# Scalar engine's ring production: first turn of each layer peeled out of the hardware loop, with its own set of halo waits

A Trainium2 kernel in raw Bass, reviewed for correctness before it was run.

## The reference

~~~python
import numpy as np
import jax
import jax.numpy as jnp
def _softmax(x, axis=-1):
    return jax.nn.softmax(x, axis=axis)
def _gelu(x):
    return jax.nn.gelu(x, approximate=True)
def _silu(x):
    return jax.nn.silu(x)
def _sigmoid(x):
    return jax.nn.sigmoid(x)
def _layernorm(x, axis=-1, eps=1e-5):
    m = jnp.mean(x, axis=axis, keepdims=True)
    v = jnp.var(x, axis=axis, keepdims=True)
    return (x - m) / jnp.sqrt(v + eps)
def _scatter_add(tgt, idx, src, axis=0):
    return tgt.at[idx].add(src)
def _segment_sum(src, seg, n):
    return jax.ops.segment_sum(src, seg, n)
kernel_name = 'mk_conv_preact_d4_conv_nchw32_7b67e4'
def setup_inputs(seed: int = 0):
    np.random.seed(seed)
    _w = jnp.asarray
    def _rec_inputs():
        import jax
        import jax.numpy as jnp
        _gk = jax.random.key(seed)
        x = -0.0001329 + 0.9999 * jax.random.normal(jax.random.fold_in(_gk, 1), (8, 32, 384, 384), jnp.float32)
        return x
    x = _rec_inputs()
    def _L0_conv_setup():
        import jax, jax.numpy as jnp
        import numpy as np
        from jax import lax
        B, C, H, W = (16, 32, 384, 384)
        NK = 32
        K = 3
        HID = 128
        key = jax.random.key(seed)
        ks = jax.random.split(key, 5)
        x = jax.random.normal(ks[0], (B, C, H, W), dtype=jnp.float32)
        w1 = jax.random.normal(ks[1], (C, HID), dtype=jnp.float32) * (1.0 / np.sqrt(C))
        b1 = jnp.zeros((HID,), dtype=jnp.float32)
        w2 = jax.random.normal(ks[2], (HID, NK * K * K), dtype=jnp.float32) * (1.0 / np.sqrt(HID))
        b2 = jnp.zeros((NK * K * K,), dtype=jnp.float32)
        return {'x': x, 'w1': w1, 'b1': b1, 'w2': w2, 'b2': b2}
    _L0_conv_all = _L0_conv_setup()
    _L0_conv_in = {k: v for k, v in _L0_conv_all.items() if k in ('w1', 'b1', 'w2', 'b2', )}
    del _L0_conv_all
    def _L1_conv_setup():
        import jax, jax.numpy as jnp
        import numpy as np
        from jax import lax
        def ste_sign(t):
            return t + lax.stop_gradient(jnp.sign(t) - t)
        key = jax.random.key(seed)
        kx, kw = jax.random.split(key)
        x = jax.random.normal(kx, (8, 32, 384, 384), dtype=jnp.float32)
        W = jax.random.normal(kw, (32, 32, 3, 3), dtype=jnp.float32)
        return {'x': x, 'W': W}
    _L1_conv_all = _L1_conv_setup()
    _L1_conv_in = {k: v for k, v in _L1_conv_all.items() if k in ('W', )}
    del _L1_conv_all
    def _L2_conv_setup():
        import jax, jax.numpy as jnp
        import numpy as np
        from jax import lax
        B, C, H, W = (16, 32, 384, 384)
        NK = 32
        K = 3
        HID = 128
        key = jax.random.key(seed)
        ks = jax.random.split(key, 5)
        x = jax.random.normal(ks[0], (B, C, H, W), dtype=jnp.float32)
        w1 = jax.random.normal(ks[1], (C, HID), dtype=jnp.float32) * (1.0 / np.sqrt(C))
        b1 = jnp.zeros((HID,), dtype=jnp.float32)
        w2 = jax.random.normal(ks[2], (HID, NK * K * K), dtype=jnp.float32) * (1.0 / np.sqrt(HID))
        b2 = jnp.zeros((NK * K * K,), dtype=jnp.float32)
        return {'x': x, 'w1': w1, 'b1': b1, 'w2': w2, 'b2': b2}
    _L2_conv_all = _L2_conv_setup()
    _L2_conv_in = {k: v for k, v in _L2_conv_all.items() if k in ('w1', 'b1', 'w2', 'b2', )}
    del _L2_conv_all
    def _L3_conv_setup():
        import jax, jax.numpy as jnp
        import numpy as np
        from jax import lax
        B, C, H, W = (16, 32, 384, 384)
        NK = 32
        K = 3
        HID = 128
        key = jax.random.key(seed)
        ks = jax.random.split(key, 5)
        x = jax.random.normal(ks[0], (B, C, H, W), dtype=jnp.float32)
        w1 = jax.random.normal(ks[1], (C, HID), dtype=jnp.float32) * (1.0 / np.sqrt(C))
        b1 = jnp.zeros((HID,), dtype=jnp.float32)
        w2 = jax.random.normal(ks[2], (HID, NK * K * K), dtype=jnp.float32) * (1.0 / np.sqrt(HID))
        b2 = jnp.zeros((NK * K * K,), dtype=jnp.float32)
        return {'x': x, 'w1': w1, 'b1': b1, 'w2': w2, 'b2': b2}
    _L3_conv_all = _L3_conv_setup()
    _L3_conv_in = {k: v for k, v in _L3_conv_all.items() if k in ('w1', 'b1', 'w2', 'b2', )}
    del _L3_conv_all
    return {
        "x": x,
        "L0_conv_w1": _L0_conv_in["w1"],
        "L0_conv_b1": _L0_conv_in["b1"],
        "L0_conv_w2": _L0_conv_in["w2"],
        "L0_conv_b2": _L0_conv_in["b2"],
        "L1_conv_W": _L1_conv_in["W"],
        "L2_conv_w1": _L2_conv_in["w1"],
        "L2_conv_b1": _L2_conv_in["b1"],
        "L2_conv_w2": _L2_conv_in["w2"],
        "L2_conv_b2": _L2_conv_in["b2"],
        "L3_conv_w1": _L3_conv_in["w1"],
        "L3_conv_b1": _L3_conv_in["b1"],
        "L3_conv_w2": _L3_conv_in["w2"],
        "L3_conv_b2": _L3_conv_in["b2"],
    }
def reference(x, L0_conv_w1, L0_conv_b1, L0_conv_w2, L0_conv_b2, L1_conv_W, L2_conv_w1, L2_conv_b1, L2_conv_w2, L2_conv_b2, L3_conv_w1, L3_conv_b1, L3_conv_w2, L3_conv_b2):
    import jax
    import jax.numpy as jnp
    def _L0_conv_ref(x, w1, b1, w2, b2):
        import jax, jax.numpy as jnp
        import numpy as np
        from jax import lax
        B, C, H, W = (16, 32, 384, 384)
        NK = 32
        K = 3
        HID = 128
        b, c, h, w = x.shape
        pooled = x.mean(axis=(2, 3))
        hdn = jax.nn.relu(pooled @ w1 + b1)
        kernels = (hdn @ w2 + b2).reshape(b, NK, K, K)
        xg = x[:, :NK].reshape(1, b * NK, h, w)
        wgt = kernels.reshape(b * NK, 1, K, K)
        pad = K // 2
        out = lax.conv_general_dilated(xg, wgt, window_strides=(1, 1), padding=[(pad, pad), (pad, pad)], feature_group_count=b * NK, dimension_numbers=('NCHW', 'OIHW', 'NCHW'))
        return out.reshape(b, NK, h, w)
    def _L1_conv_ref(x, W):
        import jax, jax.numpy as jnp
        import numpy as np
        from jax import lax
        def ste_sign(t):
            return t + lax.stop_gradient(jnp.sign(t) - t)
        xb = ste_sign(x)
        wb = ste_sign(W)
        out = lax.conv_general_dilated(xb, wb, window_strides=(1, 1), padding=[(1, 1), (1, 1)], dimension_numbers=('NCHW', 'OIHW', 'NCHW'))
        return out
    def _L2_conv_ref(x, w1, b1, w2, b2):
        import jax, jax.numpy as jnp
        import numpy as np
        from jax import lax
        B, C, H, W = (16, 32, 384, 384)
        NK = 32
        K = 3
        HID = 128
        b, c, h, w = x.shape
        pooled = x.mean(axis=(2, 3))
        hdn = jax.nn.relu(pooled @ w1 + b1)
        kernels = (hdn @ w2 + b2).reshape(b, NK, K, K)
        xg = x[:, :NK].reshape(1, b * NK, h, w)
        wgt = kernels.reshape(b * NK, 1, K, K)
        pad = K // 2
        out = lax.conv_general_dilated(xg, wgt, window_strides=(1, 1), padding=[(pad, pad), (pad, pad)], feature_group_count=b * NK, dimension_numbers=('NCHW', 'OIHW', 'NCHW'))
        return out.reshape(b, NK, h, w)
    def _L3_conv_ref(x, w1, b1, w2, b2):
        import jax, jax.numpy as jnp
        import numpy as np
        from jax import lax
        B, C, H, W = (16, 32, 384, 384)
        NK = 32
        K = 3
        HID = 128
        b, c, h, w = x.shape
        pooled = x.mean(axis=(2, 3))
        hdn = jax.nn.relu(pooled @ w1 + b1)
        kernels = (hdn @ w2 + b2).reshape(b, NK, K, K)
        xg = x[:, :NK].reshape(1, b * NK, h, w)
        wgt = kernels.reshape(b * NK, 1, K, K)
        pad = K // 2
        out = lax.conv_general_dilated(xg, wgt, window_strides=(1, 1), padding=[(pad, pad), (pad, pad)], feature_group_count=b * NK, dimension_numbers=('NCHW', 'OIHW', 'NCHW'))
        return out.reshape(b, NK, h, w)
    def _gn(v, G=16, eps=1e-5):
        B_, C_, H_, W_ = v.shape
        g = v.reshape(B_, G, C_ // G, H_, W_)
        m = jnp.mean(g, axis=(2, 3, 4), keepdims=True)
        s = jnp.var(g, axis=(2, 3, 4), keepdims=True)
        return ((g - m) / jnp.sqrt(s + eps)).reshape(v.shape)
    def _ln_c(v, eps=1e-6):
        m = jnp.mean(v, axis=1, keepdims=True)
        s = jnp.var(v, axis=1, keepdims=True)
        return (v - m) / jnp.sqrt(s + eps)
    def _ln_t(v, eps=1e-5):
        m = jnp.mean(v, axis=-1, keepdims=True)
        s = jnp.var(v, axis=-1, keepdims=True)
        return (v - m) / jnp.sqrt(s + eps)
    def _to_tokens(v):
        B_, C_, H_, W_ = v.shape
        return v.reshape(B_, C_, H_ * W_).transpose(0, 2, 1)
    def _from_tokens(t, like):
        B_, C_, H_, W_ = like.shape
        return t.transpose(0, 2, 1).reshape(B_, C_, H_, W_)
    x = x + _L0_conv_ref(_gn(x), L0_conv_w1, L0_conv_b1, L0_conv_w2, L0_conv_b2)
    x = x + _L1_conv_ref(_gn(x), L1_conv_W)
    x = x + _L2_conv_ref(_gn(x), L2_conv_w1, L2_conv_b1, L2_conv_w2, L2_conv_b2)
    x = x + _L3_conv_ref(_gn(x), L3_conv_w1, L3_conv_b1, L3_conv_w2, L3_conv_b2)
    return x
_drawn_inputs = setup_inputs
def setup_inputs(seed=0):
    import zlib
    import numpy as np
    out = dict(_drawn_inputs(seed))
    spreads = {'L0_conv_b1': (0.0, 0.1),
     'L0_conv_b2': (0.0, 0.1),
     'L2_conv_b1': (0.0, 0.736),
     'L2_conv_b2': (0.0, 0.497),
     'L3_conv_b1': (0.0, 0.712),
     'L3_conv_b2': (0.0, 0.469)}
    factors = {'L2_conv_w1': 64.0, 'L2_conv_w2': 4.727, 'L3_conv_w1': 64.0, 'L3_conv_w2': 4.706}
    for name, (base, spread) in spreads.items():
        noise = np.random.default_rng([zlib.crc32(name.encode()), seed]).standard_normal(out[name].shape)
        drawn = base * np.exp(spread * noise) if base else spread * noise
        out[name] = jnp.asarray(drawn.astype(out[name].dtype))
    for name, factor in factors.items():
        out[name] = (out[name] * factor).astype(out[name].dtype)
    return out
~~~

## The kernel before

This version passed the check below.

Parts that the change does not touch are left out, as marked.

~~~python
from contextlib import ExitStack
import numpy as np
import concourse.bass as bass
from concourse import mybir
from concourse.alu_op_type import AluOpType as ALU
ACT = mybir.ActivationFunctionType
AX = mybir.AxisListType
F32 = mybir.dt.float32
F16 = mybir.dt.float16
B, C, H, W = 8, 32, 384, 384
HID = 128
TAPS = 9
S = 2
R = 4
CH = 16
P = S * CH * R
HV = C // CH
G = H // R
WS = W // S
DG = 4
BG = 2
BANKS = DG // BG
NB = BG * WS
DUOS = G // DG
SLOTS = 4
HALO_SLOTS = 2
TURNS = DUOS // SLOTS
RG = SLOTS * DG
WP = WS + 2
LAYERS = 4
DENSE = 1
DEPTHWISE = [0, 2, 3]
GN_EPS = 1e-5
X_SCALE = 64.0
W_SCALE = 1024.0
STORE_LAG = 4
LOAD_LAG = 5
AHEAD = TURNS
AHEAD_LAYER = 2
CHUNKS = AHEAD * BANKS * HV
AHEAD_LAG = 4
AHEAD_STAT_LAG = 1
STAT_LAG = 4
EDGE_COPIES = 6
WRAP_COPIES = 3
IDLE_COLUMNS = 128
IDLE_PRODUCTS_STATS = 35
IDLE_PRODUCTS_POOLED = 30
IDLE_PRODUCTS_WEIGHTS = 55
IDLE_PRODUCTS_SIGNS = 35
CENTER, SIDES, EDGES = range(3)
def shape_constants():
# ... lines 53 to 57 left out
    for q in p:
        for s_out in range(S):
            for r_out in range(R):
                def enter(kind, y, x):
                    dy, dx = y - r_out, x - s_out
                    if abs(dy) <= 1 and abs(dx) <= 1:
                        use[q, kind, s_out, r_out, dy + 1, dx + 1] = 1.0
                enter(CENTER, row[q], parity[q])
# ... lines 66 to 73 left out
C_SAME = P
C_USE = C_SAME + CH
C_ALL = C_USE + 3 * S * R * TAPS
def halo_value(s, layer, j, k):
    per_turn = EDGE_COPIES * SLOTS // HALO_SLOTS
    upto = EDGE_COPIES * (k // HALO_SLOTS + 1)
    return (s * (LAYERS * TURNS * per_turn) + j * per_turn + (layer * TURNS * per_turn + upto + per_turn)) * 16
def wrap_value(s, layer, j):
    return (s * (LAYERS * TURNS) + j + (layer * TURNS + 1)) * (WRAP_COPIES * 16)
class Step:
    def __init__(self, j, k, i):
        self.j, self.k, self.i = j, k, i
    def lagged(self, lag):
        if self.i is not None and not 0 <= self.i - lag < DUOS:
            return None
        return self.j + (self.k - lag) // SLOTS, (self.k - lag) % SLOTS
def steps(eng, lag, peeled_end=0, drain=True):
    peeled = -(-lag // SLOTS)
    for i in range(peeled * SLOTS):
        yield Step(i // SLOTS, i % SLOTS, i)
    with eng.Fori(peeled, TURNS - peeled_end) as j:
        for k in range(SLOTS):
            yield Step(j, k, None)
    for i in range((TURNS - peeled_end) * SLOTS, DUOS + (lag if drain else 0)):
        yield Step(i // SLOTS, i % SLOTS, i)
def for_samples(eng, body):
    with eng.Fori(0, B - 1) as s:
        body(s, False)
    body(B - 1, True)
def conv_preact_kernel(nc, x, w1, b1, w2, b2, w_dense, consts, out):
    ctx = ExitStack()
    with ctx:
        def sb(name, shape, dt):
            return ctx.enter_context(nc.sbuf_tensor(name, shape, dt))
        def sem(name):
            return ctx.enter_context(nc.semaphore(name))
        y = sb("y", [P, HV, G, WS], F32)
        ring = sb("ring", [P, 2, HV, RG, WP], F16)
        halo = sb("halo", [P, HALO_SLOTS, 2, HV, DG, WP], F16)
        zero_row = sb("zero_row", [S * CH, 2, HV, WP], F16)
        xn = sb("xn", [P, HV, DG * WS], F32)
# ... lines 115 to 142 left out
        acc = ctx.enter_context(nc.psum_tensor("acc", [P, 2, HV, BANKS, 512], F32))
# ... lines 144 to 155 left out
        def replicas():
            for s in range(S):
                for r in range(R):
                    first = s * CH * R + r
                    yield slice(first, first + (CH - 1) * R + 1, R)
        params_in = sem("params_in")
        dense_in = [sem(f"dense_in{v}") for v in range(HV)]
# ... lines 163 to 185 left out
        low_ready = [sem(f"low_ready{h}") for h in range(HV)]
        halo_copied = [sem(f"halo_copied{k}") for k in range(HALO_SLOTS)]
        acc_full = [[sem(f"acc_full{k}{h}") for h in range(HV)] for k in range(SLOTS)]
        halo_wrapped = {0: sem("halo_wrapped_above"), SLOTS - 1: sem("halo_wrapped_below")}
# ... lines 190 to 200 left out
        def slot_uses(s, layer, j):
            return s * (LAYERS * TURNS) + j + (layer * TURNS + 1)
        def seen_count(s, layer, j):
            return s * (LAYERS * (TURNS - 1)) + j + (layer * (TURNS - 1) + 1)
        def acc_uses(s, layer, j, k):
            return s * (LAYERS * DUOS // 2) + j * (SLOTS // 2) + (layer * DUOS // 2 + k // 2 + 1)
        def chunks_before(s, j, k):
            return s * CHUNKS + j * SLOTS + k
        def duo_rows(j, k):
            return y[:, :, bass.ds(j * RG + k * DG, DG), :]
        def wait_halo_free(eng, s, layer, j, k):
            before = (k - HALO_SLOTS) % SLOTS
            eng.wait_ge(ring_released[before], slot_uses(s, layer, j) + (0 if k < HALO_SLOTS else 1))
            settle(eng)
        def copy_edge(eng, layer, k, below, g, ng, src):
            done = halo_wrapped[k] if (below, g, ng) in ((0, 0, 1), (1, DG - 1, 1)) else halo_copied[k % HALO_SLOTS]
            tile = halo[:, k % HALO_SLOTS].rearrange("p a v g w -> p (a v) (g w)")
            held = ring[:].rearrange("p a v g w -> p (a v) (g w)")
            zeros = zero_row[:].rearrange("p a v w -> p (a v) w")
            nv = HV if layer == DENSE else 2 * HV
            row = 0 if below else R - 1
            for part0, n, place, shift in ((0, S * CH, below, 0), (0, CH, 2 + below, -1), (CH, CH, 2 + below, 1)):
                size = ng * WP - abs(shift)
                at = slice(part0 * R + place, (part0 + n - 1) * R + place + 1, R)
                from_at = slice(part0 * R + row, (part0 + n - 1) * R + row + 1, R)
                d0, s0 = max(shift, 0), max(-shift, 0)
                dst = tile[at, 0:nv, g * WP + d0:g * WP + d0 + size]
                if src is None:
                    from_ = zeros[0:n, 0:nv, s0:s0 + size]
                else:
                    from_ = held[from_at, 0:nv, src * WP + s0:src * WP + s0 + size]
                eng.dma_start(dst, from_).then_inc(done, 16)
        block = ctx.enter_context(nc.Block())
        @block.sync
        def _(sp):
            def load(s, j, k):
                sp.dma_start(duo_rows(j, k), x[s, :, :, bass.ds(j * RG + k * DG, DG), :]).then_inc(loaded[k], 16)
            for i in range(SLOTS):
                load(0, 0, i)
            with sp.Fori(1, TURNS) as j:
                for k in range(SLOTS):
                    sp.wait_ge(loaded[k], j * 16)
                    load(0, j, k)
            def copy_halo(s, layer, j, k):
                wait_halo_free(sp, s, layer, j, k)
                for below in (0, 1):
                    g0, ng = (1, DG - 1) if not below and k == 0 else (0, DG - (below and k == SLOTS - 1))
                    copy_edge(sp, layer, k, below, g0, ng, k * DG + g0 + (1 if below else -1))
            def sample(s, last):
                for layer in range(LAYERS):
                    final = layer == LAYERS - 1
                    looks_ahead = layer == AHEAD_LAYER and not last
                    lag = AHEAD_LAG if looks_ahead else 1 if not final else STORE_LAG if last else LOAD_LAG
                    for step in steps(sp, lag):
                        made = step.lagged(0)
                        if made:
                            if layer == DENSE:
                                for h in range(HV):
                                    sp.wait_ge(high_ready[h], duo_count(s, layer, *made) + 1)
                                    settle(sp)
                            else:
                                for h in range(HV):
                                    sp.wait_ge(low_ready[h], split_count(s, layer, *made) + 1)
                                    settle(sp)
                        target = step.lagged(1)
                        if target:
                            copy_halo(s, layer, *target)
                        chunk = step.lagged(AHEAD_LAG) if looks_ahead else None
                        if chunk:
                            j, k = chunk
                            sp.wait_ge(ahead_used, chunks_before(s, j, k) + 1)
                            settle(sp)
                            first = (DUOS - AHEAD) * DG + j * DG + (k // HV) * BG
                            sp.dma_start(ahead[:], x[s + 1, :, k % HV, bass.ds(first, BG), :]
                                         .rearrange("p g w -> p (g w)")).then_inc(ahead_in, 16)
                        done = step.lagged(STORE_LAG) if final else None
                        if done:
                            j, k = done
                            for h in range(HV):
                                sp.wait_ge(acc_free[k % 2][h], acc_uses(s, layer, j, k) + 1)
                                settle(sp)
                            sp.dma_start(out[s, :, :, bass.ds(j * RG + k * DG, DG), :], duo_rows(j, k))\
                                .then_inc(stored[k], 16)
                        gone = step.lagged(LOAD_LAG) if final and not last else None
                        if gone:
                            j, k = gone
                            sp.wait_ge(stored[k], (s * TURNS + j + 1) * 16)
                            settle(sp)
                            sp.wait_ge(loaded[k], (s * TURNS + j + TURNS) * 16)
                            settle(sp)
                            load(s + 1, j, k)
            sp.wait_ge(cleared, 2)
            for_samples(sp, sample)
            for k in range(SLOTS):
                sp.wait_ge(stored[k], B * TURNS * 16)
        @block.gpsimd
        def _(pool):
            for start in credited:
                pool.sem_inc(start, 1)
            for start in halo_copied:
                pool.sem_inc(start, 16 * EDGE_COPIES * SLOTS // HALO_SLOTS)
            pool.memset(ring[:].rearrange("p a v g w -> p (a v g w)").bitcast(F32), 0.0).then_inc(cleared, 1)
            pool.memset(zero_row[:].rearrange("p a v w -> p (a v w)").bitcast(F32), 0.0).then_inc(cleared, 1)
            pool.wait_ge(cleared, 2)
            def sample(s, last):
                for layer in range(LAYERS):
                    wait_halo_free(pool, s, layer, 0, 0)
                    copy_edge(pool, layer, 0, 0, 0, 1, None)
                    for step in steps(pool, 1):
                        made = step.lagged(0)
                        if made and layer != DENSE:
                            j, k = made
                            for h in range(HV):
                                pool.wait_ge(high_ready[h], duo_count(s, layer, j, k) + 1)
                                spot = ring[:, :, h, k * DG:(k + 1) * DG, 1:WS + 1]
                                nc.gpsimd.tensor_tensor(spot[:, 1], xn[:, h].rearrange("p (g w) -> p g w", g=DG),
                                                        spot[:, 0], ALU.subtract).then_inc(low_ready[h], 1)
                        if made and made[1] == 1 and not (isinstance(made[0], int) and made[0] == 0):
                            pool.wait_ge(halo_wrapped[SLOTS - 1], wrap_value(s, layer, made[0] - 1))
                            settle(pool)
                            pool.sem_inc(wrap_below_seen, 1)
                        target = step.lagged(1)
                        if target and target[1] in halo_wrapped and step.i != 1:
                            j, k = target
                            wait_halo_free(pool, s, layer, j, k)
                            if made:
                                for h in range(HV):
                                    if layer == DENSE:
                                        pool.wait_ge(high_ready[h], duo_count(s, layer, *made) + 1)
                                    else:
                                        pool.wait_ge(low_ready[h], split_count(s, layer, *made) + 1)
                                    settle(pool)
                            if k == 0:
                                copy_edge(pool, layer, k, 0, 0, 1, RG - 1)
                            else:
                                copy_edge(pool, layer, k, 1, DG - 1, 1,
                                          None if isinstance(j, int) and j == TURNS - 1 else 0)
            for_samples(pool, sample)
        @block.scalar
        def _(act):
            act.dma_start(cst[:], consts).then_inc(params_in, 16)
            for n in range(3):
                for at in replicas():
                    act.dma_start(w1_sb[at, n], w1[n].rearrange("(v c) m -> c v m", v=HV)).then_inc(params_in, 16)
                    act.dma_start(b2_sb[at, n], b2[n].rearrange("(v c t) -> c v t", v=HV, t=TAPS))\
                        .then_inc(params_in, 16)
                act.dma_start(w2_sb[:, n, :], w2[n]).then_inc(params_in, 16)
                act.dma_start(b1_sb[:, n:n + 1], b1[n].rearrange("(m a) -> m a", a=1)).then_inc(params_in, 16)
            for v in range(HV):
                for at in replicas():
                    act.dma_start(dense_raw[v][at, :], w_dense[v * CH:(v + 1) * CH, :]).then_inc(dense_in[v], 16)
            act.wait_ge(cleared, 2)
            act.wait_ge(dense_ready, 1)
            def sample(s, last):
                for layer in range(LAYERS):
                    if layer != DENSE:
                        act.wait_ge(var_ready, s * len(DEPTHWISE) + DEPTHWISE.index(layer) + 1)
                        nc.scalar.activation(std[:], var[:], ACT.Sqrt).then_inc(std_ready, 1)
                    act.wait_ge(affine_ready, s * LAYERS + layer + 1)
                    with act.Fori(0, TURNS) as j:
                        for k in range(SLOTS):
                            act.wait_ge(ring_released[k], slot_uses(s, layer, j))
                            k_next = (k + 1) % SLOTS
                            j_next = j if k == SLOTS - 1 else j - 1
                            act.wait_ge(halo_copied[k_next % HALO_SLOTS], halo_value(s, layer, j_next, k_next))
                            if k_next == 0:
                                act.wait_ge(halo_wrapped[k_next], wrap_value(s, layer, j))
                            elif k_next in halo_wrapped:
                                act.wait_ge(wrap_below_seen, seen_count(s, layer, j))
                            for h in range(HV):
                                if layer == 0 and h == 0:
                                    act.wait_ge(loaded[k], (s * TURNS + j + 1) * 16)
                                src = y[:, h, bass.ds(j * RG + k * DG, DG), :]
                                dst = ring[:, 0, h, k * DG:(k + 1) * DG, 1:WS + 1]
                                if layer == DENSE:
                                    nc.scalar.activation(dst, src, ACT.Sign, bias=neg_mean[:, h:h + 1])\
                                        .then_inc(high_ready[h], 1)
                                    continue
                                n = split_count(s, layer, j, k)
                                held = xn[:, h].rearrange("p (g w) -> p g w", g=DG)
                                act.wait_ge(low_ready[h], n)
                                nc.scalar.activation(held, src, ACT.Identity, bias=x_add[:, h:h + 1],
                                                     scale=x_mul[:, h:h + 1]).then_inc(xn_ready, 1)
                                act.wait_ge(xn_ready, (n - 1) * HV + h + 1)
                                nc.scalar.copy(dst, held).then_inc(high_ready[h], 1)
            for_samples(act, sample)
        @block.vector
        def _(dve):
            count = [0]
            def bank_stats(h, j, k):
                for bank in range(BANKS):
                    ins = nc.vector.bn_stats(
                        stats[:, h, bass.ds(j * (SLOTS * BANKS) + (k * BANKS + bank), 1), :]
                        .rearrange("p a b -> p (a b)"),
                        y[:, h, bass.ds(j * RG + (k * DG + bank * BG), BG), :].rearrange("p a b -> p (a b)"))
                return ins
            def row_stats(j, k):
                for h in range(HV):
                    ins = bank_stats(h, j, k)
                ins.then_inc(duo_stats, 1)
            def chunk_stats(s, j, k):
                dve.wait_ge(ahead_in, (chunks_before(s, j, k) + 1) * 16)
                nc.vector.bn_stats(ahead_stats[:, k % HV, bass.ds(j * BANKS + k // HV, 1), :].rearrange("p a b -> p (a b)"),
                                   ahead[:]).then_inc(ahead_used, 1)
            with dve.Fori(0, TURNS) as j:
                for k in range(SLOTS):
                    dve.wait_ge(loaded[k], (j + 1) * 16)
                    row_stats(j, k)
            def setup(ins):
                count[0] += 1
                ins.then_inc(setup_chain, 1)
                dve.wait_ge(setup_chain, count[0])
            dve.wait_ge(params_in, 16 * PARAM_DMAS)
            setup(nc.vector.tensor_scalar(w1_sb[:], w1_sb[:], 1.0 / (S * R), None, ALU.mult))
            signs = stage.rearrange("p (o t) -> p o t", t=TAPS)
            for v in range(HV):
                dve.wait_ge(dense_in[v], 16 * S * R)
                setup(nc.vector.tensor_scalar(stage, dense_raw[v], 0.0, None, ALU.is_lt))
                setup(nc.vector.scalar_tensor_tensor(stage, dense_raw[v], 0.0, stage, ALU.is_gt, ALU.subtract))
                for h in range(HV):
                    for kind in range(3):
                        for s_out in range(S):
                            for c0 in range(0, CH, CH // 2):
                                shape = [P, CH // 2, R, TAPS]
                                term = acc[:, 0, 0, (c0 > 0) * 1, 0:CH // 2 * R * TAPS]\
                                    .rearrange("p (c r t) -> p c r t", r=R, t=TAPS)
                                o = h * CH + c0
                                setup(nc.vector.tensor_tensor(
                                    term, signs[:, o:o + CH // 2, :].unsqueeze(2).to_broadcast(shape),
                                    use[:, kind, s_out, :].rearrange("p (r t) -> p r t", r=R).unsqueeze(1)
                                    .to_broadcast(shape), ALU.mult))
                                dst = w_signs[:, v, h, kind, :].rearrange("p (s c r) -> p s c r", s=S, r=R)
                                with nc.allow_low_precision(reason="one term of each sum is not zero"):
                                    nc.vector.tensor_reduce(dst[:, s_out, c0:c0 + CH // 2, :], term, AX.X, ALU.add)
            setup(nc.vector.memset(tap_max[:], 0.0))
            dve.sem_inc(dense_ready, 1)
            links = [0, 0]
            def link(ins, s=None):
                ins.then_inc(chain, 1)
                if s is None:
                    links[0] += 1
                    dve.wait_ge(chain, links[0])
                else:
                    links[1] += 1
                    dve.wait_ge(chain, s * CHAIN + (links[0] + links[1]))
            def aggregate(h):
                return nc.vector.bn_aggr(agg[:, h, :], stats[:, h].rearrange("p g s -> p (g s)"))
            def head(s, n_layer, n_split, w_at):
                dve.wait_ge(mean_ready, n_layer)
                link(nc.vector.tensor_tensor(dev[:], agg[:, :, 0], ps_mean, ALU.subtract), s)
                link(nc.vector.tensor_tensor(spread[:], dev[:], dev[:], ALU.mult), s)
                nc.vector.tensor_tensor(spread[:], spread[:], agg[:, :, 1], ALU.add).then_inc(spread_ready, 1)
                dve.wait_ge(group_var_ready, n_split)
                nc.vector.tensor_scalar(var[:], ps_var, GN_EPS, None, ALU.add).then_inc(var_ready, 1)
                dve.wait_ge(std_ready, n_split)
                link(nc.vector.reciprocal(rstd[:], std[:]), s)
                link(nc.vector.scalar_tensor_tensor(newton[:], rstd[:], -0.5, rstd[:], ALU.mult, ALU.mult), s)
                link(nc.vector.tensor_tensor(newton[:], newton[:], var[:], ALU.mult), s)
                link(nc.vector.scalar_tensor_tensor(rstd[:], newton[:], 1.5, rstd[:], ALU.add, ALU.mult), s)
                nc.vector.tensor_tensor(pooled[:], dev[:], rstd[:], ALU.mult).then_inc(pooled_ready, 1)
                link(nc.vector.tensor_scalar(x_mul[:], rstd[:], X_SCALE, None, ALU.mult), s)
                nc.vector.scalar_tensor_tensor(x_add[:], ps_mean, -1.0, x_mul[:], ALU.mult, ALU.mult)\
                    .then_inc(affine_ready, 1)
                dve.wait_ge(hidden_sum_ready, n_split)
                nc.vector.tensor_scalar(hidden[:], ps_hidden.to_broadcast([HID, P]),
                                        b1_sb[:, w_at:w_at + 1], 0.0, ALU.add, ALU.max).then_inc(hidden_ready, 1)
            dve.wait_ge(duo_stats, DUOS)
            for h in range(HV):
                last_agg = aggregate(h)
            last_agg.then_inc(agg_ready, 1)
            head(None, 1, 1, 0)
            def sample(s, last):
                links[1] = 0
                for layer in range(LAYERS):
                    n_layer = s * LAYERS + layer + 1
                    if layer == DENSE:
                        dve.wait_ge(mean_ready, n_layer)
                        nc.vector.tensor_scalar(neg_mean[:], ps_mean, -1.0, None, ALU.mult).then_inc(affine_ready, 1)
                    else:
                        n_split = s * len(DEPTHWISE) + DEPTHWISE.index(layer) + 1
                        w_at = DEPTHWISE.index(layer)
                        if layer > 0:
                            head(s, n_layer, n_split, w_at)
                        if layer == AHEAD_LAYER + 1 and not last:
                            chunk_stats(s, TURNS - 1, SLOTS - 2)
                        dve.wait_ge(taps_ready, n_split)
                        for h in range(HV):
                            pick = nc.vector.tensor_tensor(
                                picked[:, h], ps_taps.rearrange("p (v c t) -> p v c t", v=HV, t=TAPS)[:, h],
                                same_ch.unsqueeze(2).to_broadcast([P, CH, TAPS]), ALU.mult)
                        link(pick, s)
                        link(nc.vector.tensor_reduce(taps[:], picked.rearrange("p v c t -> p v t c"), AX.X, ALU.add), s)
                        link(nc.vector.tensor_tensor(taps[:], taps[:], b2_sb[:, w_at], ALU.add), s)
                        link(nc.vector.tensor_reduce(tap_max[:], taps[:], AX.X, ALU.max, apply_absolute_value=True), s)
                        link(nc.vector.tensor_scalar(tap_max[:], tap_max[:], 1.0 / W_SCALE, 1e-30, ALU.mult, ALU.max), s)
                        link(nc.vector.reciprocal(tap_inv[:], tap_max[:]), s)
                        for h in range(HV):
                            high = nc.vector.tensor_scalar(parts[:, h, 0], taps[:, h], tap_inv[:, h:h + 1], None,
                                                           ALU.mult)
                        link(high, s)
                        for h in range(HV):
                            low = nc.vector.scalar_tensor_tensor(parts[:, h, 1], taps[:, h], tap_inv[:, h:h + 1],
                                                                 parts[:, h, 0], ALU.mult, ALU.subtract)
                        link(low, s)
                        for h in range(HV):
                            shape = [P, 2, 3 * S * R, TAPS]
                            link(nc.vector.tensor_tensor(
                                masked[h], parts[:, h].unsqueeze(2).to_broadcast(shape),
                                use.rearrange("p k s (r t) -> p (k s r) t", t=TAPS).unsqueeze(1).to_broadcast(shape),
                                ALU.mult), s)
                            link(nc.vector.tensor_reduce(by_place[:, h], masked[h], AX.X, ALU.add), s)
                            shape = [P, 2 * 3 * S, CH, R]
                            nc.vector.tensor_tensor(
                                w_split[:, h].rearrange("p a k (s c r) -> p (a k s) c r", s=S, r=R),
                                by_place[:, h].rearrange("p a (n r) -> p (a n) r", r=R).unsqueeze(2).to_broadcast(shape),
                                same_ch.unsqueeze(1).unsqueeze(3).to_broadcast(shape), ALU.mult)\
                                .then_inc(weights_ready, 1)
                        link(nc.vector.tensor_scalar(out_mul[:], tap_max[:], 1.0 / X_SCALE, None, ALU.mult), s)
                        settle(dve)
                    final = layer == LAYERS - 1
                    looks_ahead = layer == AHEAD_LAYER and not last
                    if layer == AHEAD_LAYER + 1 and not last:
                        chunk_stats(s, TURNS - 1, SLOTS - 1)
                        dve.wait_ge(ahead_used, chunks_before(s, TURNS - 1, SLOTS - 1) + 2)
                        settle(dve)
                        nc.vector.tensor_copy(
                            stats[:, :, (DUOS - AHEAD) * BANKS:, :].rearrange("p v g s -> p v (g s)"),
                            ahead_stats[:].rearrange("p v g s -> p v (g s)")).then_inc(duo_stats, AHEAD)
                    loop = steps(dve, STAT_LAG, 1, False) if final and not last else \
                        steps(dve, 0) if final else \
                        steps(dve, AHEAD_STAT_LAG if looks_ahead else 0, 1, False)
                    for step in loop:
                        j, k = step.j, step.k
                        uses = acc_uses(s, layer, j, k)
                        def add(h):
                            dve.wait_ge(acc_full[k][h], slot_uses(s, layer, j) + 1)
                            dst = y[:, h, bass.ds(j * RG + k * DG, DG), :]\
                                .rearrange("p (b g) w -> p b (g w)", g=BG)
                            src = acc[:, k % 2, h, :, 0:NB]
                            if layer == DENSE:
                                ins = nc.vector.tensor_tensor(dst, src, dst, ALU.add)
# ... lines 542 to 544 left out
                            ins.then_inc(acc_free[k % 2][h], 1)
                        if step.i == DUOS - 1 and not final:
                            for h in range(HV):
                                add(h)
# ... lines 549 to 560 left out
                        for h in range(HV):
                            add(h)
                        if not final:
                            for h in range(HV):
                                dve.wait_ge(acc_free[k % 2][h], uses + 1)
                            row_stats(j, k)
                        chunk = step.lagged(AHEAD_STAT_LAG) if looks_ahead else None
                        if chunk:
                            chunk_stats(s, *chunk)
                        if final and not last:
                            arrived = step.lagged(STAT_LAG)
                            if arrived and not (step.i and step.i - STAT_LAG >= DUOS - AHEAD):
                                dve.wait_ge(loaded[arrived[1]], (s * TURNS + arrived[0] + TURNS + 1) * 16)
                                row_stats(*arrived)
                            if step.i == DUOS - 3:
# ... lines 576 to 585 left out
        def _(pe):
# ... lines 587 to 609 left out
            def sample(s, last):
                for layer in range(LAYERS):
# ... lines 612 to 628 left out
                    def terms(h, k):
                        now = slice(k * DG, (k + 1) * DG)
                        if layer == DENSE:
                            return [(w_signs[:, v, h], ring[:, 0, v, now], halo[:, k % HALO_SLOTS, 0, v])
                                    for v in range(HV)]
                        return [(w_split[:, h, a_w], ring[:, a_x, h, now], halo[:, k % HALO_SLOTS, a_x, h])
                                for a_w, a_x in ((0, 0), (0, 1), (1, 0))]
                    def full(h, k, w, tile, first=False, last=False):
                        for bank in range(BANKS):
                            src = tile[:, bank * BG:(bank + 1) * BG, 1:1 + WS]
                            mm = nc.tensor.matmul(acc[:, k % 2, h, bank, 0:NB], w, src, start=first, stop=last)
                        return mm
                    def sides(h, k, w, tile):
                        for turn in range(BANKS):
                            for left in (True, False):
                                bank = turn if left else 1 - turn
                                k0, m0, off = (64, 0, 0) if left else (0, 64, 2)
                                src = tile[k0:k0 + 64, bank * BG:(bank + 1) * BG, off:off + WS]
                                nc.tensor.matmul(acc[m0:m0 + 64, k % 2, h, bank, 0:NB],
                                                 w[k0:k0 + 64, m0:m0 + 64], src, start=False, stop=False)
                    def produced(h, j, k):
                        if layer == DENSE:
                            pe.wait_ge(high_ready[h], duo_count(s, layer, j, k) + 1)
                        else:
                            if isinstance(j, int) and j == 0 and k == 0:
                                pe.wait_ge(weights_ready, (n_split - 1) * HV + h + 1)
                            pe.wait_ge(low_ready[h], split_count(s, layer, j, k) + 1)
                    def centers(h, j, k):
                        pe.wait_ge(acc_free[k % 2][h], acc_uses(s, layer, j, k))
                        for n, (w, tile, _) in enumerate(terms(h, k)):
                            full(h, k, w[:, CENTER], tile, first=(n == 0))
                    def all_sides(h, k):
                        for w, tile, _ in terms(h, k):
                            sides(h, k, w[:, SIDES], tile)
                    def inside(j, k, small_between=None):
# ... lines 664 to 666 left out
                        for h in range(HV):
                            if layer != DENSE:
                                produced(h, j, k)
                            centers(h, j, k)
                            if isinstance(j, int) and j == 0 and k == 0:
                                all_sides(h, k)
                        if small_between:
                            small_between()
                        if not (isinstance(j, int) and j == 0 and k == 0):
                            for h in range(HV):
                                all_sides(h, k)
                    def halo_in(j, k):
                        pe.wait_ge(halo_copied[k % HALO_SLOTS], halo_value(s, layer, j, k))
                        if k in halo_wrapped:
                            pe.wait_ge(halo_wrapped[k], wrap_value(s, layer, j))
# ... lines 682 to 694 left out
                    for k in range(2, SLOTS):
                        inside(0, k)
                        edges(0, k)
                    with pe.Fori(1, TURNS - 1) as j:
                        for k in range(SLOTS):
                            inside(j, k)
                            edges(j, k)
                    j = TURNS - 1
                    for k in range(SLOTS - 1):
                        inside(j, k)
# ... lines 705 to 732 left out
PARAM_DMAS = 1 + 3 * (2 * S * R + 2)
CHAIN = 63
def kernel(**inputs):
    import concourse.bacc as bacc
    from concourse.bass_utils import run_bass_kernel_spmd
    def lay(a):
# ... lines 739 to 747 left out
    aps = {name: nc.dram_tensor(name, a.shape, mybir.dt.from_np(a.dtype), kind="ExternalInput").ap()
           for name, a in arrays.items()}
    out = nc.dram_tensor("out", (B, P, HV, G, WS), F32, kind="ExternalOutput").ap()
# ... lines 751 to 756 left out
~~~

## The change

The scalar engine fills a four-slot ring with normalised or signed rows, and before rewriting a slot it waits for the halo copies that read the slot's previous contents. In the first turn of a layer, the first duo's upper edge comes from zeros and not from the ring, so slot 3 need not wait for that duo's halo. The turn body becomes a function, called once with the integer 0 and then from a loop over the remaining turns. The first call leaves out the halo waits at slot 3, so production at the start of a layer can run further ahead of the halo DMAs.

~~~diff
--- before.py
+++ after.py
@@ -356,15 +356,17 @@
                     if layer != DENSE:
                         act.wait_ge(var_ready, s * len(DEPTHWISE) + DEPTHWISE.index(layer) + 1)
                         nc.scalar.activation(std[:], var[:], ACT.Sqrt).then_inc(std_ready, 1)
                     act.wait_ge(affine_ready, s * LAYERS + layer + 1)
-                    with act.Fori(0, TURNS) as j:
+                    def turn(j):
                         for k in range(SLOTS):
                             act.wait_ge(ring_released[k], slot_uses(s, layer, j))
                             k_next = (k + 1) % SLOTS
                             j_next = j if k == SLOTS - 1 else j - 1
-                            act.wait_ge(halo_copied[k_next % HALO_SLOTS], halo_value(s, layer, j_next, k_next))
-                            if k_next == 0:
+                            first = isinstance(j, int) and k_next == 0
+                            if not first:
+                                act.wait_ge(halo_copied[k_next % HALO_SLOTS], halo_value(s, layer, j_next, k_next))
+                            if k_next == 0 and not first:
                                 act.wait_ge(halo_wrapped[k_next], wrap_value(s, layer, j))
                             elif k_next in halo_wrapped:
                                 act.wait_ge(wrap_below_seen, seen_count(s, layer, j))
                             for h in range(HV):
@@ -382,8 +384,11 @@
                                 nc.scalar.activation(held, src, ACT.Identity, bias=x_add[:, h:h + 1],
                                                      scale=x_mul[:, h:h + 1]).then_inc(xn_ready, 1)
                                 act.wait_ge(xn_ready, (n - 1) * HV + h + 1)
                                 nc.scalar.copy(dst, held).then_inc(high_ready[h], 1)
+                    turn(0)
+                    with act.Fori(1, TURNS) as j:
+                        turn(j)
             for_samples(act, sample)
         @block.vector
         def _(dve):
             count = [0]
~~~

## The check

The check is the build for the chip, then a run in the instruction-level simulator with its race detector on. The run must end, and the outputs must be finite and agree with the reference within bounds. The ways it can end:

A. it passes
B. a data race: two accesses to the same memory (SBUF, PSUM or DRAM) that nothing orders, a PSUM bank conflict among them
C. a semaphore race: a wait that different increments can meet, or an increment or clear that is not ordered with a wait and can change what the wait sees
D. deadlock or hang: instructions wait on each other for ever, whether the build finds the cycle, the simulator stops, or the run times out
E. NaN or inf turns up in an output or on the way
F. wrong values: finite, but they differ from the reference by more than the check allows
G. a read of memory that was never written or still holds another tile's data, or an access out of bounds
H. the build refuses the kernel: no space, an operand or instruction that the hardware rules do not allow, or a check of the builder such as low-precision accumulation
I. the chip stops the program with an error

## The review, before the run

The constants give DUOS = 24 and TURNS = 6. The edit drops two ACT waits at j = 0, k = 3: `halo_copied[0]` for halo (0,0), and `halo_wrapped[0]` for its wrap. The question is what those waits ordered.

**Slot 3 at turn 0, old readers.** Slot 3 holds ring rows 12 to 15 of the previous layer's turn 5.
- PE reads are covered by `act.wait_ge(ring_released[k], slot_uses(s, layer, j))`, which is kept.
- Halo (5,2) reads row 12. The k = 1 wait on `halo_copied[0]` is `halo_value(s, layer, -1, 2)` = (288s + 72·layer + 12)·16, all copies of earlier layers plus the credit of 192.
- Halo (5,3) reads rows 11 to 15. The k = 2 wait on `halo_copied[1]` has the same full value.
- The lower wrap of (5,3) and the upper wrap of (0,0) both pass `None`, so they read `zero_row`, not the ring.
- The upper wrap of (5,0) read row 15 of turn 4. It was awaited at turn 5, k = 3, inside the loop, where j is no integer and the wait remains.

**Halo (0,0) against turn 1.** This is the least obvious place. SP's copies for (0,0) read rows 0 to 2 and 1 to 4, so slots 0 and 1. ACT formerly knew they were complete from the dropped wait. Now the order goes through PE: `halo_in(0, 0)` waits for both semaphores, then PE raises `ring_released[0]`, and ACT waits for it at turn 1, k = 0. The body of `edges` is not shown. However, `wait_halo_free` already uses `ring_released[before]` as proof that the halo tile has been read, so the release must follow `halo_in`. Row 4 in slot 1 is covered too, since ACT passes k = 0 first.

**Semaphore counts.**
- `halo_copied[0]`: the next ACT wait is turn 1, k = 1, for (0,2), and needs all 12 DMAs of (0,0) and (0,2). SP issues (0,2) only after `ring_released[0]` shows (0,0) consumed. (1,0) needs made (1,1), which ACT produces after that wait. No other increments can stand in.
- `halo_wrapped[0]`: the next ACT wait is turn 1, k = 3. The (1,0) wrap is issued after `ring_released[2]` for (0,2), hence after PE saw the (0,0) wrap.
- The new condition lets `elif k_next in halo_wrapped` run for k_next = 0 when `first` holds. ACT then waits `wrap_below_seen` ≥ 20s + 5·layer + 1, exactly the value it passed at k = 2. This is redundant and cannot block.

**Sample crossing.** ACT may start sample s+1 while PE finishes (5,3). Slot 3 still waits for PE's release of (5,3) and both full halo counts. Reads of `y` wait on `loaded[k]`.

**Pool side.** Pool writes the low half of slot 3 after `high_ready`, so it inherits ACT's waits. `xn` reuse is still guarded by `low_ready[h] >= n`. For the dense layer, PE's release covers Pool's earlier reads of the ring.

**Idle PE products.** They are mostly hidden. The dropped waits carried no idle PE product of the new layer: the (0,0) copies wait only for the previous layer's `ring_released[2]`, which ACT also awaits at k = 2. No order against them is lost.

**Build.** With j = 0, `j_next` is -1. For s = 0 and layer 0 the thresholds are 96, 192 and 192, all met by the credit. Adding a negative integer to a register expression already happens in `Step.lagged`. PE and DVE use integer slices into the same tensors. `turn` is called at once, so its captured `layer` is right.

**Deadlock and numerics.** Waits are removed, and the one added is already met. Arithmetic, shapes, dtypes and trip count (1 + 5) are unchanged.

The least trusted place is the reliance on PE's release for halo (0,0), because `edges` is not visible.

A 93%, B 3%, C 1.5%, D 1%, E 0.2%, F 0.6%, G 0.2%, H 0.4%, I 0.1%

Forecast: A

## The result

The version passed the check.

## Which parts matter

Each of these was run through the same check:

- the change without its part at lines 365 to 366 (from `act.wait_ge(halo_copied[k_next % HALO_SLOTS], halo_value(s, layer, j_n`) of the kernel before: passed the check
- the change without its part at lines 386 to 386 (from `for_samples(act, sample)`) of the kernel before: deadlocked ("DeadlockException: Deadlock detected! / simulate(): machine quiescent with 7 timeline(s) still parked — deadlock: /   core 0 I-114: parked on SemWait { wait: SyncWait { sync_type: semaphore, id: 133, ant_name: Some("low_ready0"), wait_mode: sem_ge_reg, wait_value: None, wait_reg: Some("SP_tmp_111") }, receive_overhead_ns: 0 }")

## Why

The edit has two main effects. The first turn of a layer runs with j = 0 outside the hardware loop, and at k = 3 of that turn ACT no longer waits for halo (0,0) or its upper wrap. The full version passed. The version that kept the old waits at lines 365 to 366 also passed, so the peel by itself passes the check too; the full version's pass shows that the check does not need the two waits.

**Slot 3 in turn 0.** Halo (0,0) never reads slot 3. SP takes `src` = `k * DG + g0 + (1 if below else -1)`: with `g0` = 1 above, that is ring rows 0 to 2, and below it is rows 1 to 4. The first upper row comes from `copy_edge(pool, layer, 0, 0, 0, 1, None)`, which reads `zero_row`. Of the previous layer's readers of slot 3, PE is still awaited through `act.wait_ge(ring_released[k], slot_uses(s, layer, j))`, and halos (5,2) and (5,3) by the waits at k = 1 and k = 2. Their thresholds are (288s + 72·layer + 12)·16.

**Slot 0 in turn 1.** Halo (0,0) still reads rows 0 to 3 there, and ACT no longer sees its semaphore directly before rewriting. The order now runs through PE: `halo_in` waits for `halo_copied[0]`, PE releases slot 0, and ACT at turn 1, k = 0 waits for `ring_released[0]`. `wait_halo_free` relies on the same release to reuse a halo tile. Halo (0,1), which reads row 3, keeps its own wait, `halo_copied[1]` at that same k.

**Later turns.** There the wait is real: the (j,0) wrap passes `RG - 1` and reads row 15, in slot 3. Inside `Fori` j is not an int, so `first` is false and both waits stay. Had `first` been `k_next == 0` alone, ACT could overwrite row 15 under that DMA (not run).

**The `elif`.** With `first` true, k_next = 0 falls through to `elif k_next in halo_wrapped`. ACT waits for `seen_count(s, layer, 0)`, the value it already passed at k = 2, so this cannot block.

**Trip count.** `turn(0)` plus `act.Fori(1, TURNS)` makes 1 + 5 = 6 turns. The run without the calls at line 386 deadlocked. In ACT's code, `turn` is then defined and never called. In Pool's code, `pool.wait_ge(high_ready[h], ...)` stands before the subtraction that raises `low_ready[h]`; in SP's code, the waits on `low_ready[h]` stand before the halo copies. So SP waits for Pool, and Pool waits for increments that only `turn` issues. The report names `low_ready0` with an SP register, as this predicts. It is starvation, not a cycle.

The evidence does not settle how much time the dropped waits save. The code that issues the release, probably in the body of `edges`, is not printed; that the release follows `halo_in` is inferred from `wait_halo_free` and from the pass.

## On a chip

The reuse of slot 0 in turn 1 now rests on PE's release following PE's halo wait, and the instruction that carries the release is not printed. The Trainium skill's page on PSUM says that an increment attached to the engine instruction fires on completion, while one on a trailing nop does not prove completion. Nothing shown covers a run on a chip.

## The review in hindsight

The review was right, and two steps decided it. It listed which ring rows the halo copies concerned read, which showed that (0,0) takes its top row from `zero_row` and never touches slot 3. It then asked what else the dropped wait had guarded, found slot 0 in turn 1, and replaced the direct wait with the path through `halo_in` and `ring_released[0]`. It also noticed the fall-through into the `elif` and computed that the threshold was already met.

One sentence is loose: "the (0,0) copies wait only for the previous layer's `ring_released[2]`". That holds for Pool's zero wrap. SP's copies for (0,0) also stand behind the `low_ready` or `high_ready` waits for duos (0,0) and (0,1). The conclusion does not suffer, because those waits concern what ACT and Pool produce and no idle PE product of the new layer: ACT issues the `high_ready` increments itself, and in the depthwise layers it waits for `low_ready` of both duos before producing k = 2.

## What to carry to other kernels

When a change removes a wait, list every buffer the awaited DMA reads or writes, not only the one about to be rewritten, and find for each the wait that now orders its next use, through another engine if need be. When a loop is peeled so that its first trip can differ, check that the test is true only in that trip, that an altered `if` does not send it into an unwanted `elif`, and that peeled and looped trips still add up. The run without the calls shows the cost of missing trips: the engines downstream starve and the program deadlocks.
